# A change to a kernel

A Trainium2 kernel in raw Bass. Each change is traced through the code before it is run; then its result is given, and at the end why.

## The inputs

From the reference program:

~~~python
kernel_name = 'mk_cond_resid_d1_seqx_r4_3925ba'
_drawn_inputs = setup_inputs
def setup_inputs(seed: int=0):
    np.random.seed(seed)
    _w = jnp.asarray
    def _rec_inputs():
        import jax
        import jax.numpy as jnp
        _rk = jax.random.key(seed)
        x = -0.000125 + 0.9999 * jax.random.normal(jax.random.fold_in(_rk, 1), (64, 64, 256), jnp.float32)
        _lenS = 64 - jax.random.randint(jax.random.fold_in(_rk, 7), (64,), 0, max(1, 64 // 4) + 1, jnp.int32)
        _lenS2 = 64 - jax.random.randint(jax.random.fold_in(_rk, 8), (64,), 0, max(1, 64 // 4) + 1, jnp.int32)
        cond_512 = 0.0061147 + 1.02565 * jax.random.normal(jax.random.fold_in(_rk, 11), (64, 128), jnp.float32)
        return (x, cond_512)
    x, cond_512 = _rec_inputs()
    def _L0_cond_setup():
        import jax, jax.numpy as jnp
        import numpy as np
        B, S, D, H, C = (8, 1024, 256, 64, 128)
        INIT_RANGE = 0.01
        key = jax.random.key(seed)
        ks = jax.random.split(key, 6)
        return {'hidden_states': jax.random.normal(ks[0], (B, S, D), dtype=jnp.float32), 'conditions': jax.random.normal(ks[1], (B, C), dtype=jnp.float32), 'down_project': jax.random.normal(ks[2], (D, H), dtype=jnp.float32) * INIT_RANGE, 'down_gamma': jax.random.normal(ks[3], (C, H), dtype=jnp.float32), 'down_beta': jnp.zeros((C, H), dtype=jnp.float32), 'up_project': jax.random.normal(ks[4], (H, D), dtype=jnp.float32) * INIT_RANGE, 'up_gamma': jax.random.normal(ks[5], (C, D), dtype=jnp.float32), 'up_beta': jnp.zeros((C, D), dtype=jnp.float32)}
    _L0_cond_all = _L0_cond_setup()
    _L0_cond_in = {k: v for k, v in _L0_cond_all.items() if k in ('down_project', 'down_gamma', 'down_beta', 'up_project', 'up_gamma', 'up_beta')}
    del _L0_cond_all
    return {'x': x, 'cond_512': cond_512, 'L0_cond_down_project': _L0_cond_in['down_project'], 'L0_cond_down_gamma': _L0_cond_in['down_gamma'], 'L0_cond_down_beta': _L0_cond_in['down_beta'], 'L0_cond_up_project': _L0_cond_in['up_project'], 'L0_cond_up_gamma': _L0_cond_in['up_gamma'], 'L0_cond_up_beta': _L0_cond_in['up_beta']}
def setup_inputs(seed=0):
    import zlib
    import numpy as np
    out = dict(_drawn_inputs(seed))
    spreads = {'L0_cond_down_beta': (0.0, 0.1), 'L0_cond_up_beta': (0.0, 0.1)}
    factors = {'L0_cond_down_project': 2.7, 'L0_cond_down_gamma': 2.726, 'L0_cond_up_gamma': 2.7}
    for name, (base, spread) in spreads.items():
        noise = np.random.default_rng([zlib.crc32(name.encode()), seed]).standard_normal(out[name].shape)
        drawn = base * np.exp(spread * noise) if base else spread * noise
        out[name] = jnp.asarray(drawn.astype(out[name].dtype))
    for name, factor in factors.items():
        out[name] = (out[name] * factor).astype(out[name].dtype)
    return out
~~~

## The kernel

This version passes the check below.

~~~python
from contextlib import ExitStack
import concourse.bass as bass
from concourse import mybir
F32 = mybir.dt.float32
BF16 = mybir.dt.bfloat16
ALU = mybir.AluOpType
ACT = mybir.ActivationFunctionType
P = 128
B, S, D = 64, 64, 256
H, C = 64, 128
J = P // S
NQ = B // J
T = 4
NG = NQ // T
DC = D // P
NT = T * S
PARTS = 3
BH = B // 2
QH = NQ // 2
ACT_SLOTS = 4
W_SLOTS = 4
DVE_SUMS = 2
LAST_PIECES = ((0, 2), (2, 1), (3, 1))
WARM = (4, 2)
def adapter_kernel(nc, x, cond, down_project, down_gamma, down_beta,
                   up_project, up_gamma, up_beta, out):
    x_groups = x.rearrange("(g i j) s d -> g (j s) i d", i=T, j=J)
    out_groups = out.rearrange("(g i j) s d -> g (j s) i d", i=T, j=J)
    with ExitStack() as ctx:
        def sbuf(name, shape, dt=F32):
            return ctx.enter_context(nc.sbuf_tensor(name, shape, dt))
        def bank(name, dt=F32):
            return ctx.enter_context(nc.psum_tensor(name, [P, 512], dt))
        def sem(name):
            return ctx.enter_context(nc.semaphore(name))
        x_sb = sbuf("x_sb", [P, NG, T, D])
        out_sb = sbuf("out_sb", [P, NG, T, D])
        cond_sb = sbuf("cond_sb", [B, C])
        up_cond = sbuf("up_cond", [C, 2, D])
        down_cond = sbuf("down_cond", [C, 2, J, H])
        dp_sb = sbuf("dp_sb", [P, DC, H])
        up_sb = sbuf("up_sb", [P, 2, D])
        ident = sbuf("ident", [P, P])
        fold = sbuf("fold", [P, S])
        same_half = sbuf("same_half", [P, J, H])
        onehot = sbuf("onehot", [PARTS * BH, BH], BF16)
        spread = sbuf("spread", [PARTS * BH, BH, H], BF16)
        condT = sbuf("condT", [C, B])
        condT4 = sbuf("condT4", [C, PARTS + 1, BH])
        parts = sbuf("parts", [P, 2 * D], BF16)
        later_parts = sbuf("later_parts", [PARTS * BH, 2 * D], BF16)
        middle = sbuf("middle", [P, 2 * D], BF16)
        low = sbuf("low", [P, 2 * D], BF16)
        rest = sbuf("rest", [P, 2 * D])
        coef = sbuf("coef", [P, NG, 2, T])
        xT = sbuf("xT", [P, 2, DC, T, J, S])
        row_sum = sbuf("row_sum", [P, NG, T])
        sum_diag = sbuf("sum_diag", [P, 2, T, S])
        scaled = sbuf("scaled", [P, 2, 2, T, S])
        down_sum = sbuf("down_sum", [P, 2, T, S])
        act = sbuf("act", [P, ACT_SLOTS, T, P])
        w_mul = sbuf("w_mul", [P, W_SLOTS, 2 * D])
        w_add = sbuf("w_add", [P, W_SLOTS, 2 * D])
        w_up = sbuf("w_up", [P, NQ, D])
        xT_ps = [bank(f"xT_ps{c}") for c in range(DC)]
        down_ps = [bank(f"down_ps{n}") for n in range(2)]
        up_ps = [bank(f"up_ps{n}") for n in range(T // 2)]
        ug_ps = bank("ug_ps")
        ub_ps = bank("ub_ps")
        x_in = [sem(f"x_in{g}") for g in range(NG)]
        cond_in = sem("cond_in")
        up_cond_in = sem("up_cond_in")
        down_cond_in = sem("down_cond_in")
        dp_in = sem("dp_in")
        up_in = sem("up_in")
        out_done = sem("out_done")
        zeroed = sem("zeroed")
        ident_ready = sem("ident_ready")
        onehot_ready = sem("onehot_ready")
        fold_ready = sem("fold_ready")
        same_half_ready = sem("same_half_ready")
        spread_ready = sem("spread_ready")
        act_zeroed = sem("act_zeroed")
        condT_ps_ready = sem("condT_ps_ready")
        condT_ready = sem("condT_ready")
        coef_ps_ready = sem("coef_ps_ready")
        coef_ready = sem("coef_ready")
        rows_ps_ready = sem("rows_ps_ready")
        high_ready = sem("high_ready")
        rest_ready = sem("rest_ready")
        middle_ready = sem("middle_ready")
        middle0_ready = sem("middle0_ready")
        low0_ready = sem("low0_ready")
        low_ready = sem("low_ready")
        later_parts_in = sem("later_parts_in")
        xT_ps_ready = sem("xT_ps_ready")
        xT_ready = sem("xT_ready")
        dve_sums_ready = sem("dve_sums_ready")
        act_sums_ready = sem("act_sums_ready")
        sum_diag_ready = sem("sum_diag_ready")
        ugb_ps_ready = sem("ugb_ps_ready")
        w_mul_ready = sem("w_mul_ready")
        w_add_ready = sem("w_add_ready")
        w_up_ready = sem("w_up_ready")
        down_ps_ready = sem("down_ps_ready")
        scaled_ready = sem("scaled_ready")
        down_ready = sem("down_ready")
        act_ready = sem("act_ready")
        up_ps_ready = sem("up_ps_ready")
        out_ready = sem("out_ready")
        block = ctx.enter_context(nc.Block())
        STEPS = range(-2, NG + 1)
        @block.sync
        def _(sp):
            sp.dma_start(cond_sb[:, :], cond).then_inc(cond_in, 16)
            sp.dma_start(up_cond[:, 0, :], up_gamma).then_inc(up_cond_in, 16)
            sp.dma_start(x_sb[:, 0], x_groups[0]).then_inc(x_in[0], 16)
            for g in range(1, NG):
                sp.dma_start(x_sb[:, g], x_groups[g]).then_inc(x_in[g], 16)
                if g == 1:
                    sp.dma_start(dp_sb[:, :, :], down_project.rearrange("(c p) h -> p c h", p=P)).then_inc(dp_in, 16)
                    for k, src in enumerate((down_gamma, down_beta)):
                        sp.dma_start(down_cond[:, k], src.unsqueeze(1).to_broadcast([C, J, H])).then_inc(down_cond_in, 16)
                    for j in range(J):
                        sp.dma_start(up_sb[j * H:(j + 1) * H, :, :],
                                     up_project.unsqueeze(1).to_broadcast([H, 2, D])).then_inc(up_in, 16)
            last_block = slice(PARTS * BH, P)
            for part, (src, ready) in enumerate(((parts, high_ready), (middle, middle_ready), (low, low_ready))):
                sp.wait_ge(ready, 1)
                sp.dma_start(later_parts[part * BH:(part + 1) * BH, :], src[last_block, :]).then_inc(later_parts_in, 16)
            for g in range(NG - 1):
                sp.wait_ge(out_ready, 2 * (g + 1))
                sp.dma_start(out_groups[g], out_sb[:, g]).then_inc(out_done, 16)
            for n, (first, count) in enumerate(LAST_PIECES):
                sp.wait_ge(out_ready, 2 * (NG - 1) + first + count)
                tiles = slice(first, first + count)
                sp.dma_start(out_groups[NG - 1][:, tiles, :], out_sb[:, NG - 1, tiles, :]).then_inc(out_done, 16)
            sp.wait_ge(out_done, 16 * (NG - 1 + len(LAST_PIECES)))
        @block.gpsimd
        def _(pool):
            nc.gpsimd.memset(ident[:, :], 0.0).then_inc(zeroed, 1)
            pool.wait_ge(zeroed, 1)
            nc.gpsimd.affine_select(out=ident[:, :], in_=ident[:, :], compare_op=ALU.not_equal, fill=1.0,
                                    base=0, pattern=[[-1, P]], channel_multiplier=1).then_inc(ident_ready, 1)
            nc.gpsimd.memset(onehot[:, :], 0.0).then_inc(zeroed, 1)
            nc.gpsimd.memset(fold[:, :], 0.0).then_inc(zeroed, 1)
            pool.wait_ge(zeroed, 3)
            for part in range(PARTS):
                if part >= 1:
                    pool.wait_ge(onehot_ready, part)
                nc.gpsimd.affine_select(out=onehot[:, :], in_=onehot[:, :], compare_op=ALU.not_equal,
                                        fill=1.0, base=-BH * part, pattern=[[-1, BH]],
                                        channel_multiplier=1).then_inc(onehot_ready, 1)
            for j in range(J):
                if j >= 1:
                    pool.wait_ge(fold_ready, j)
                nc.gpsimd.affine_select(out=fold[:, :], in_=fold[:, :], compare_op=ALU.not_equal,
                                        fill=1.0, base=-S * j, pattern=[[-1, S]],
                                        channel_multiplier=1).then_inc(fold_ready, 1)
            nc.gpsimd.memset(act[:, :, :, :], 0.0).then_inc(act_zeroed, 1)
            def place_sums(g):
                pool.wait_ge(dve_sums_ready, g + 1)
                pool.wait_ge(act_sums_ready, (T - DVE_SUMS) * (g + 1))
                if g == 0:
                    pool.wait_ge(fold_ready, J)
                if g >= 2:
                    pool.wait_ge(down_ps_ready, g - 1)
                nc.gpsimd.tensor_tensor(sum_diag[:, g % 2], fold[:, :].unsqueeze(1).to_broadcast([P, T, S]),
                                        row_sum[:, g, :].unsqueeze(2).to_broadcast([P, T, S]),
                                        ALU.mult).then_inc(sum_diag_ready, 1)
            def add_w(n):
                pool.wait_ge(w_mul_ready, n + 1)
                pool.wait_ge(w_add_ready, n + 1)
                nc.gpsimd.tensor_tensor(w_up[:, 2 * n:2 * n + 2, :].rearrange("p q d -> p (q d)"),
                                        w_mul[:, n % W_SLOTS, :], w_add[:, n % W_SLOTS, :],
                                        ALU.add).then_inc(w_up_ready, 1)
            for s in STEPS:
                if s + 2 < NG:
                    place_sums(s + 2)
                if 0 <= s + 1 < NG:
                    add_w(2 * (s + 1))
                    add_w(2 * (s + 1) + 1)
        @block.scalar
        def _(act_e):
            act_e.dma_start(up_cond[:, 1, :], up_beta).then_inc(up_cond_in, 16)
            act_e.wait_ge(rows_ps_ready, 1)
            nc.scalar.activation(parts[:, :], ug_ps[:, :], ACT.Copy).then_inc(high_ready, 1)
            def middle_part():
                rows = slice(BH, 2 * BH)
                act_e.wait_ge(rest_ready, 1)
                nc.scalar.activation(parts[rows, :], rest[rows, :], ACT.Copy).then_inc(middle0_ready, 1)
            def move_xT(g):
                banks = up_ps if g == 0 else xT_ps
                for c in range(DC):
                    act_e.wait_ge(xT_ps_ready, DC * g + c + 1)
                    if c == 0 and g >= 2:
                        act_e.wait_ge(down_ps_ready, g - 1)
                    nc.scalar.activation(xT[:, g % 2, c].rearrange("p i j s -> p (i j s)"), banks[c][:, :],
                                         ACT.Copy).then_inc(xT_ready, 1)
                    if g == 0 and c == 0:
                        middle_part()
            def row_sums(g):
                act_e.wait_ge(x_in[g], 16)
                for i in range(DVE_SUMS, T):
                    nc.scalar.activation(out_sb[:, g, i, :], x_sb[:, g, i, :], ACT.Copy,
                                         accum_out=row_sum[:, g, i:i + 1]).then_inc(act_sums_ready, 1)
            def move_ub(n):
                act_e.wait_ge(ugb_ps_ready, n + 1)
                if n >= W_SLOTS:
                    act_e.wait_ge(w_up_ready, n - W_SLOTS + 1)
                nc.scalar.activation(w_add[:, n % W_SLOTS, :], ub_ps[:, :], ACT.Copy).then_inc(w_add_ready, 1)
            def relu(g):
                act_e.wait_ge(down_ready, g + 1)
                if g == 0:
                    act_e.wait_ge(act_zeroed, 1)
                if g >= ACT_SLOTS:
                    act_e.wait_ge(up_ps_ready, 2 * (g - ACT_SLOTS + 1))
                for j in range(J):
                    rows = slice(j * H, (j + 1) * H)
                    nc.scalar.activation(act[rows, g % ACT_SLOTS, :, j * S:(j + 1) * S],
                                         down_sum[rows, g % 2], ACT.Relu).then_inc(act_ready, 1)
            for s in STEPS:
                if s == 0:
                    move_ub(2)
                if s + 2 < NG:
                    move_xT(s + 2)
                if 0 <= s + 1 < NG and s != 0:
                    move_ub(2 * (s + 1))
                if 0 <= s < NG:
                    relu(s)
                if s == -2:
                    row_sums(0)
                if s == -1:
                    row_sums(1)
                if 0 <= s + 1 < NG:
                    move_ub(2 * (s + 1) + 1)
                if s >= -1 and s + 3 < NG:
                    row_sums(s + 3)
        @block.vector
        def _(dve):
            nc.vector.memset(same_half[:, :, :], 0.0).then_inc(same_half_ready, 1)
            dve.wait_ge(same_half_ready, 1)
            for j in range(J):
                nc.vector.memset(same_half[j * S:(j + 1) * S, j, :], 1.0).then_inc(same_half_ready, 1)
            dve.wait_ge(condT_ps_ready, 1)
            nc.vector.tensor_copy(condT4[:, 0:PARTS, :], xT_ps[0][:, 0:BH].unsqueeze(1).to_broadcast(
                [C, PARTS, BH])).then_inc(condT_ready, 1)
            nc.vector.tensor_copy(condT4[:, PARTS, :], xT_ps[0][:, BH:B]).then_inc(condT_ready, 1)
            nc.vector.tensor_copy(condT[:, :], xT_ps[0][:, 0:B]).then_inc(condT_ready, 1)
            dve.wait_ge(onehot_ready, PARTS)
            for k in range(2):
                cols = slice(k * BH // 2, (k + 1) * BH // 2)
                nc.vector.tensor_copy(spread[:, cols, :], onehot[:, cols].unsqueeze(2).to_broadcast(
                    [PARTS * BH, BH // 2, H])).then_inc(spread_ready, 1)
            def move_coef():
                dve.wait_ge(coef_ps_ready, 1)
                for k in range(2):
                    for j in range(J):
                        rows = slice(j * H, (j + 1) * H)
                        src = down_ps[1][rows, k * B:(k + 1) * B].rearrange("p (g i j) -> p g i j", i=T, j=J)
                        nc.vector.tensor_copy(coef[rows, :, k, :], src[:, :, :, j]).then_inc(coef_ready, 1)
            def lower_parts():
                block = [slice(k * BH, (k + 1) * BH) for k in range(4)]
                last_two = slice(2 * BH, 4 * BH)
                dve.wait_ge(high_ready, 1)
                nc.vector.tensor_tensor(rest[:, :], ug_ps[:, :], parts[:, :], ALU.subtract).then_inc(rest_ready, 1)
                dve.wait_ge(rest_ready, 1)
                nc.vector.tensor_copy(middle[last_two, :], rest[last_two, :]).then_inc(middle_ready, 1)
                dve.wait_ge(middle_ready, 1)
                for rows, dst, done in ((block[2], parts, low0_ready), (block[3], low, low_ready)):
                    nc.vector.tensor_tensor(dst[rows, :], rest[rows, :], middle[rows, :],
                                            ALU.subtract).then_inc(done, 1)
            def row_sums(g):
                dve.wait_ge(x_in[g], 16)
                nc.vector.tensor_reduce(row_sum[:, g, 0:DVE_SUMS], x_sb[:, g, 0:DVE_SUMS, :],
                                        mybir.AxisListType.X, ALU.add).then_inc(dve_sums_ready, 1)
            def multiply_w(n):
                dve.wait_ge(ugb_ps_ready, n + 1)
                if n == 0:
                    dve.wait_ge(up_in, 16 * J)
                if n >= W_SLOTS:
                    dve.wait_ge(w_up_ready, n - W_SLOTS + 1)
                nc.vector.tensor_tensor(w_mul[:, n % W_SLOTS, :], ug_ps[:, :],
                                        up_sb[:, :, :].rearrange("p k d -> p (k d)"), ALU.mult).then_inc(w_mul_ready, 1)
            def add_x(g):
                count, banks = (2, up_ps) if g < NG - 1 else (1, [ug_ps, ub_ps] + up_ps)
                for n in range(T // count):
                    dve.wait_ge(up_ps_ready, 2 * g + n + 1)
                    tiles = slice(count * n, count * (n + 1))
                    nc.vector.scalar_tensor_tensor(
                        out=out_sb[:, g, tiles, :].rearrange("p i d -> p (i d)"),
                        in0=x_sb[:, g, tiles, :].rearrange("p i d -> p (i d)"), scalar=2.0,
                        in1=banks[n][:, 0:count * D], op0=ALU.mult, op1=ALU.add).then_inc(out_ready, 1)
            def scale_down(g):
                dve.wait_ge(down_ps_ready, g + 1)
                if g == 0:
                    dve.wait_ge(coef_ready, 2 * J)
                factors = coef[:, g].rearrange("p k i -> p (k i)").unsqueeze(2).to_broadcast([P, 2 * T, S])
                nc.vector.tensor_tensor(scaled[:, g % 2].rearrange("p k i s -> p (k i) s"),
                                        down_ps[g % 2][:, :].rearrange("p (n s) -> p n s", s=S),
                                        factors, ALU.mult).then_inc(scaled_ready, 1)
                dve.wait_ge(scaled_ready, g + 1)
                if g >= 2:
                    dve.wait_ge(act_ready, J * (g - 1))
                nc.vector.tensor_tensor(down_sum[:, g % 2], scaled[:, g % 2, 0], scaled[:, g % 2, 1],
                                        ALU.add).then_inc(down_ready, 1)
            for s in STEPS:
                if s == -2:
                    row_sums(0)
                    lower_parts()
                    move_coef()
                if s == -1:
                    multiply_w(0)
                    row_sums(1)
                    multiply_w(1)
                    scale_down(0)
                    row_sums(2)
                if s >= 0:
                    if s == 0:
                        multiply_w(2)
                    if s + 1 < NG:
                        scale_down(s + 1)
                    if 1 <= s < NG - 1:
                        multiply_w(2 * (s + 1))
                    if s + 3 < NG:
                        row_sums(s + 3)
                    if s >= 1:
                        add_x(s - 1)
                    if s + 1 < NG:
                        multiply_w(2 * (s + 1) + 1)
        @block.tensor
        def _(pe):
            mm = nc.tensor.matmul
            pe.wait_ge(ident_ready, 1)
            def keep_warm(n):
                for _ in range(n):
                    mm(down_ps[0][:, 0:P], ident[:, :], ident[:, :], start=True, stop=True)
            keep_warm(WARM[0])
            pe.wait_ge(cond_in, 16)
            nc.tensor.transpose(xT_ps[0][:, 0:B], cond_sb[:, :], ident[0:B, 0:B]).then_inc(condT_ps_ready, 1)
            keep_warm(WARM[1])
            def coef_rows():
                pe.wait_ge(condT_ready, 3)
                pe.wait_ge(down_cond_in, 32)
                for k in range(2):
                    last = mm(down_ps[1][:, k * B:(k + 1) * B], down_cond[:, k].rearrange("p j h -> p (j h)"),
                              condT[:, :], start=True, stop=True)
                last.then_inc(coef_ps_ready, 1)
            def batch_rows():
                pe.wait_ge(condT_ready, 2)
                pe.wait_ge(up_cond_in, 32)
                mm(ug_ps[:, :], condT4[:, :, :].rearrange("p k b -> p (k b)"),
                   up_cond[:, :, :].rearrange("p k d -> p (k d)"), start=True, stop=True).then_inc(rows_ps_ready, 1)
            def transpose_x(g):
                banks = up_ps if g == 0 else xT_ps
                pe.wait_ge(x_in[g], 16)
                for c in range(DC):
                    if g >= 2:
                        pe.wait_ge(xT_ready, DC * (g - 1) + c + 1)
                    elif g == 1 and c == 0:
                        pe.wait_ge(condT_ready, 3)
                    for i in range(T):
                        last = nc.tensor.transpose(banks[c][:, i * P:(i + 1) * P],
                                                   x_sb[:, g, i, c * P:(c + 1) * P], ident[:, :])
                    last.then_inc(xT_ps_ready, 1)
            def spread_rows(n):
                if n == 0:
                    pe.wait_ge(middle0_ready, 1)
                    pe.wait_ge(low0_ready, 1)
                else:
                    pe.wait_ge(w_mul_ready, n)
                    pe.wait_ge(w_add_ready, n)
                if 2 * n == QH:
                    pe.wait_ge(later_parts_in, 16 * PARTS)
                if 2 * n < QH:
                    pe.wait_ge(spread_ready, 2 * J * n * 2 // BH + 1)
                for q in (2 * n, 2 * n + 1):
                    first = J * (q % QH)
                    pick = spread[:, first:first + J, :].rearrange("p b h -> p (b h)")
                    for k, rows in enumerate((ug_ps, ub_ps)):
                        last = mm(rows[:, (q % 2) * D:(q % 2 + 1) * D], pick,
                                  (parts if q < QH else later_parts)[0:PARTS * BH, k * D:(k + 1) * D],
                                  start=True, stop=True)
                last.then_inc(ugb_ps_ready, 1)
            def down(g):
                pe.wait_ge(xT_ready, DC * (g + 1))
                if g == 0:
                    pe.wait_ge(dp_in, 16)
                    pe.wait_ge(same_half_ready, 1 + J)
                if g == 1:
                    pe.wait_ge(coef_ready, 2 * J)
                if g >= 2:
                    pe.wait_ge(scaled_ready, g - 1)
                for c in range(DC):
                    for j in range(J):
                        mm(down_ps[g % 2][j * H:(j + 1) * H, 0:NT], dp_sb[:, c, :],
                           xT[:, g % 2, c, :, j, :], start=c == 0, stop=c == DC - 1)
                pe.wait_ge(sum_diag_ready, g + 1)
                mm(down_ps[g % 2][:, NT:2 * NT], same_half[:, :, :].rearrange("p j h -> p (j h)"),
                   sum_diag[:, g % 2].rearrange("p i s -> p (i s)"), start=True, stop=True).then_inc(down_ps_ready, 1)
            def up(g):
                pe.wait_ge(act_ready, J * (g + 1))
                count, banks = (2, up_ps) if g < NG - 1 else (1, [ug_ps, ub_ps] + up_ps)
                for n in range(T // count):
                    pe.wait_ge(w_up_ready, 2 * g + count * n // 2 + 1)
                    if g == 0 and n == 0:
                        pe.wait_ge(xT_ready, DC)
                    if g >= 1 and banks[n] in up_ps:
                        pe.wait_ge(out_ready, 2 * (g - 1) + up_ps.index(banks[n]) + 1)
                    if banks[n] is ug_ps:
                        pe.wait_ge(w_mul_ready, NQ // 2)
                    if banks[n] is ub_ps:
                        pe.wait_ge(w_add_ready, NQ // 2)
                    for i in range(count * n, count * (n + 1)):
                        last = mm(banks[n][:, (i % count) * D:(i % count + 1) * D], act[:, g % ACT_SLOTS, i, :],
                                  w_up[:, T * g + i, :], start=True, stop=True)
                    last.then_inc(up_ps_ready, 1)
            batch_rows()
            transpose_x(0)
            transpose_x(1)
            spread_rows(0)
            coef_rows()
            down(0)
            spread_rows(1)
            for s in range(NG + 1):
                if s + 1 < NG:
                    down(s + 1)
                if 1 <= s < NG - 2:
                    transpose_x(s + 2)
                if s + 1 < NG:
                    spread_rows(2 * (s + 1))
                if s == 0:
                    transpose_x(2)
                if s >= 1:
                    up(s - 1)
                if s + 1 < NG:
                    spread_rows(2 * (s + 1) + 1)
_INS = ['x', 'cond_512', 'L0_cond_down_project', 'L0_cond_down_gamma', 'L0_cond_down_beta',
        'L0_cond_up_project', 'L0_cond_up_gamma', 'L0_cond_up_beta']
def kernel(**inputs):
    import numpy as _np
    import concourse.bacc as _bacc
    from concourse import mybir as _mybir
    from concourse.bass_utils import run_bass_kernel_spmd as _run
    nc = _bacc.Bacc("TRN2", target_bir_lowering=False, num_devices=1)
    arrays, args = {}, []
    for name in _INS:
        a = _np.ascontiguousarray(inputs[name])
        arrays[f"in_{name}"] = a
        args.append(nc.dram_tensor(f"in_{name}", a.shape, _mybir.dt.from_np(a.dtype), kind="ExternalInput").ap())
    args.append(nc.dram_tensor("out_0", (B, S, D), F32, kind="ExternalOutput").ap())
    adapter_kernel(nc, *args)
    r = _run(nc, [arrays], core_ids=[0])
    return r.results[0]["out_0"]
~~~

## The check

Each version is built for the chip and then run in the instruction-level simulator with its race detector on. The run must end, and the outputs must be finite and agree with the reference within bounds. A version can fail by a data race, a semaphore race, a deadlock, NaN or inf, wrong values, a read of memory that it has not written, or a refusal by the build. The simulator fills memory that was never written with NaN and refuses most reads of bytes that still belong to an earlier tile.

## Change 1, to the kernel above

~~~diff
--- before.py
+++ after.py
@@ -17,6 +17,8 @@
 PARTS = 3
 BH = B // 2
 QH = NQ // 2
+SUM_ROWS = PARTS * T * J
+SPLIT_STEPS = 5
 ACT_SLOTS = 4
 W_SLOTS = 4
 DVE_SUMS = 2
@@ -41,8 +43,10 @@
         dp_sb = sbuf("dp_sb", [P, DC, H])
         up_sb = sbuf("up_sb", [P, 2, D])
         ident = sbuf("ident", [P, P])
-        fold = sbuf("fold", [P, S])
-        same_half = sbuf("same_half", [P, J, H])
+        fold = sbuf("fold", [P, S], BF16)
+        half_mask = sbuf("half_mask", [P, J])
+        sum_onehot = sbuf("sum_onehot", [SUM_ROWS, T * J], BF16)
+        sum_spread = sbuf("sum_spread", [SUM_ROWS, T * J, H], BF16)
         onehot = sbuf("onehot", [PARTS * BH, BH], BF16)
         spread = sbuf("spread", [PARTS * BH, BH, H], BF16)
         condT = sbuf("condT", [C, B])
@@ -55,7 +59,9 @@
         coef = sbuf("coef", [P, NG, 2, T])
         xT = sbuf("xT", [P, 2, DC, T, J, S])
         row_sum = sbuf("row_sum", [P, NG, T])
-        sum_diag = sbuf("sum_diag", [P, 2, T, S])
+        sum_left = sbuf("sum_left", [P, PARTS - 1, T * J])
+        sum_parts = sbuf("sum_parts", [P, 2, PARTS, T * J], BF16)
+        sumT = sbuf("sumT", [SUM_ROWS, 2, S], BF16)
         scaled = sbuf("scaled", [P, 2, 2, T, S])
         down_sum = sbuf("down_sum", [P, 2, T, S])
         act = sbuf("act", [P, ACT_SLOTS, T, P])
@@ -78,7 +84,9 @@
         ident_ready = sem("ident_ready")
         onehot_ready = sem("onehot_ready")
         fold_ready = sem("fold_ready")
-        same_half_ready = sem("same_half_ready")
+        half_mask_ready = sem("half_mask_ready")
+        sum_onehot_ready = sem("sum_onehot_ready")
+        sum_spread_ready = sem("sum_spread_ready")
         spread_ready = sem("spread_ready")
         act_zeroed = sem("act_zeroed")
         condT_ps_ready = sem("condT_ps_ready")
@@ -97,7 +105,9 @@
         xT_ready = sem("xT_ready")
         dve_sums_ready = sem("dve_sums_ready")
         act_sums_ready = sem("act_sums_ready")
-        sum_diag_ready = sem("sum_diag_ready")
+        sums_split = sem("sums_split")
+        sumT_ps_ready = sem("sumT_ps_ready")
+        sumT_ready = sem("sumT_ready")
         ugb_ps_ready = sem("ugb_ps_ready")
         w_mul_ready = sem("w_mul_ready")
         w_add_ready = sem("w_add_ready")
@@ -157,17 +167,38 @@
                 nc.gpsimd.affine_select(out=fold[:, :], in_=fold[:, :], compare_op=ALU.not_equal,
                                         fill=1.0, base=-S * j, pattern=[[-1, S]],
                                         channel_multiplier=1).then_inc(fold_ready, 1)
+            nc.gpsimd.memset(sum_onehot[:, :], 0.0).then_inc(sum_onehot_ready, 1)
+            for part in range(PARTS):
+                pool.wait_ge(sum_onehot_ready, part + 1)
+                nc.gpsimd.affine_select(out=sum_onehot[:, :], in_=sum_onehot[:, :], compare_op=ALU.not_equal,
+                                        fill=1.0, base=-T * J * part, pattern=[[-1, T * J]],
+                                        channel_multiplier=1).then_inc(sum_onehot_ready, 1)
+            pool.wait_ge(sum_onehot_ready, 1 + PARTS)
+            nc.gpsimd.tensor_copy(sum_spread[:, :, :], sum_onehot[:, :].unsqueeze(2).to_broadcast(
+                [SUM_ROWS, T * J, H])).then_inc(sum_spread_ready, 1)
             nc.gpsimd.memset(act[:, :, :, :], 0.0).then_inc(act_zeroed, 1)
-            def place_sums(g):
+            def split_sums(g):
                 pool.wait_ge(dve_sums_ready, g + 1)
                 pool.wait_ge(act_sums_ready, (T - DVE_SUMS) * (g + 1))
                 if g == 0:
-                    pool.wait_ge(fold_ready, J)
+                    pool.wait_ge(half_mask_ready, 1 + J)
+                if g >= 1:
+                    pool.wait_ge(sums_split, SPLIT_STEPS * g)
                 if g >= 2:
-                    pool.wait_ge(down_ps_ready, g - 1)
-                nc.gpsimd.tensor_tensor(sum_diag[:, g % 2], fold[:, :].unsqueeze(1).to_broadcast([P, T, S]),
-                                        row_sum[:, g, :].unsqueeze(2).to_broadcast([P, T, S]),
-                                        ALU.mult).then_inc(sum_diag_ready, 1)
+                    pool.wait_ge(sumT_ps_ready, g - 1)
+                high, mid, low_part = [sum_parts[:, g % 2, part] for part in range(PARTS)]
+                nc.gpsimd.tensor_tensor(sum_left[:, 0].rearrange("p (i j) -> p i j", j=J),
+                                        row_sum[:, g, :].unsqueeze(2).to_broadcast([P, T, J]),
+                                        half_mask[:, :].unsqueeze(1).to_broadcast([P, T, J]),
+                                        ALU.mult).then_inc(sums_split, 1)
+                pool.wait_ge(sums_split, SPLIT_STEPS * g + 1)
+                nc.gpsimd.tensor_copy(high, sum_left[:, 0]).then_inc(sums_split, 1)
+                pool.wait_ge(sums_split, SPLIT_STEPS * g + 2)
+                nc.gpsimd.tensor_tensor(sum_left[:, 1], sum_left[:, 0], high, ALU.subtract).then_inc(sums_split, 1)
+                pool.wait_ge(sums_split, SPLIT_STEPS * g + 3)
+                nc.gpsimd.tensor_copy(mid, sum_left[:, 1]).then_inc(sums_split, 1)
+                pool.wait_ge(sums_split, SPLIT_STEPS * g + 4)
+                nc.gpsimd.tensor_tensor(low_part, sum_left[:, 1], mid, ALU.subtract).then_inc(sums_split, 1)
             def add_w(n):
                 pool.wait_ge(w_mul_ready, n + 1)
                 pool.wait_ge(w_add_ready, n + 1)
@@ -175,10 +206,13 @@
                                         w_mul[:, n % W_SLOTS, :], w_add[:, n % W_SLOTS, :],
                                         ALU.add).then_inc(w_up_ready, 1)
             for s in STEPS:
-                if s + 2 < NG:
-                    place_sums(s + 2)
+                if s < 0:
+                    split_sums(s + 2)
                 if 0 <= s + 1 < NG:
                     add_w(2 * (s + 1))
+                if s >= -1 and s + 3 < NG:
+                    split_sums(s + 3)
+                if 0 <= s + 1 < NG:
                     add_w(2 * (s + 1) + 1)
         @block.scalar
         def _(act_e):
@@ -204,6 +238,12 @@
                 for i in range(DVE_SUMS, T):
                     nc.scalar.activation(out_sb[:, g, i, :], x_sb[:, g, i, :], ACT.Copy,
                                          accum_out=row_sum[:, g, i:i + 1]).then_inc(act_sums_ready, 1)
+            def move_sumT(g):
+                act_e.wait_ge(sumT_ps_ready, g + 1)
+                if g >= 2:
+                    act_e.wait_ge(down_ps_ready, g - 1)
+                nc.scalar.activation(sumT[:, g % 2], down_ps[g % 2][0:SUM_ROWS, NT:NT + S],
+                                     ACT.Copy).then_inc(sumT_ready, 1)
             def move_ub(n):
                 act_e.wait_ge(ugb_ps_ready, n + 1)
                 if n >= W_SLOTS:
@@ -232,16 +272,20 @@
                     row_sums(0)
                 if s == -1:
                     row_sums(1)
+                    move_sumT(0)
+                    move_sumT(1)
+                if 0 <= s and s + 2 < NG:
+                    move_sumT(s + 2)
                 if 0 <= s + 1 < NG:
                     move_ub(2 * (s + 1) + 1)
                 if s >= -1 and s + 3 < NG:
                     row_sums(s + 3)
         @block.vector
         def _(dve):
-            nc.vector.memset(same_half[:, :, :], 0.0).then_inc(same_half_ready, 1)
-            dve.wait_ge(same_half_ready, 1)
+            nc.vector.memset(half_mask[:, :], 0.0).then_inc(half_mask_ready, 1)
+            dve.wait_ge(half_mask_ready, 1)
             for j in range(J):
-                nc.vector.memset(same_half[j * S:(j + 1) * S, j, :], 1.0).then_inc(same_half_ready, 1)
+                nc.vector.memset(half_mask[j * S:(j + 1) * S, j:j + 1], 1.0).then_inc(half_mask_ready, 1)
             dve.wait_ge(condT_ps_ready, 1)
             nc.vector.tensor_copy(condT4[:, 0:PARTS, :], xT_ps[0][:, 0:BH].unsqueeze(1).to_broadcast(
                 [C, PARTS, BH])).then_inc(condT_ready, 1)
@@ -386,7 +430,6 @@
                 pe.wait_ge(xT_ready, DC * (g + 1))
                 if g == 0:
                     pe.wait_ge(dp_in, 16)
-                    pe.wait_ge(same_half_ready, 1 + J)
                 if g == 1:
                     pe.wait_ge(coef_ready, 2 * J)
                 if g >= 2:
@@ -395,9 +438,25 @@
                     for j in range(J):
                         mm(down_ps[g % 2][j * H:(j + 1) * H, 0:NT], dp_sb[:, c, :],
                            xT[:, g % 2, c, :, j, :], start=c == 0, stop=c == DC - 1)
-                pe.wait_ge(sum_diag_ready, g + 1)
-                mm(down_ps[g % 2][:, NT:2 * NT], same_half[:, :, :].rearrange("p j h -> p (j h)"),
-                   sum_diag[:, g % 2].rearrange("p i s -> p (i s)"), start=True, stop=True).then_inc(down_ps_ready, 1)
+            def transpose_sums(g):
+                pe.wait_ge(sums_split, SPLIT_STEPS * (g + 1))
+                if g == 0:
+                    pe.wait_ge(fold_ready, J)
+                if g == 1:
+                    pe.wait_ge(coef_ready, 2 * J)
+                if g >= 2:
+                    pe.wait_ge(scaled_ready, g - 1)
+                mm(down_ps[g % 2][0:SUM_ROWS, NT:NT + S], sum_parts[:, g % 2].rearrange("p a b -> p (a b)"),
+                   fold[:, :], start=True, stop=True).then_inc(sumT_ps_ready, 1)
+            def spread_sums(g):
+                pe.wait_ge(sumT_ready, g + 1)
+                if g == 0:
+                    pe.wait_ge(sum_spread_ready, 1)
+                for i in range(T):
+                    last = mm(down_ps[g % 2][:, NT + i * S:NT + (i + 1) * S],
+                              sum_spread[:, i * J:(i + 1) * J, :].rearrange("p j h -> p (j h)"),
+                              sumT[:, g % 2], start=True, stop=True)
+                last.then_inc(down_ps_ready, 1)
             def up(g):
                 pe.wait_ge(act_ready, J * (g + 1))
                 count, banks = (2, up_ps) if g < NG - 1 else (1, [ug_ps, ub_ps] + up_ps)
@@ -421,10 +480,16 @@
             spread_rows(0)
             coef_rows()
             down(0)
+            transpose_sums(0)
             spread_rows(1)
+            spread_sums(0)
+            transpose_sums(1)
             for s in range(NG + 1):
                 if s + 1 < NG:
                     down(s + 1)
+                    spread_sums(s + 1)
+                if s + 2 < NG:
+                    transpose_sums(s + 2)
                 if 1 <= s < NG - 2:
                     transpose_x(s + 2)
                 if s + 1 < NG:
~~~

### Trace

1. Hunks in order.
 - Constants: `SUM_ROWS` = 3·4·2 = 24, `SPLIT_STEPS` = 5.
 - Buffers: `fold` becomes BF16. `same_half` gives way to `half_mask` [128,2], and `sum_onehot` [24,8] and `sum_spread` [24,8,64] arrive. `sum_diag` gives way to `sum_left`, `sum_parts` [128,2,3,8] and `sumT` [24,2,64].
 - Semaphores: `half_mask_ready`, `sum_onehot_ready`, `sum_spread_ready`, `sums_split`, `sumT_ps_ready`, `sumT_ready`.
 - Pool: builds the one-hot and its spread; `place_sums` becomes `split_sums`, and its loop is reordered.
 - Scalar: `move_sumT` reads `down_ps[g % 2][0:24, 256:320]` into `sumT`.
 - Vector: memsets for `half_mask`.
 - Tensor: `down` loses its last matmul; `transpose_sums` and `spread_sums` are added and placed in the schedule.

2. Is the arithmetic the same? `sum_left[:,0][p, 2i+j]` is `row_sum[p,i]` in half j and 0 in the other. High, mid and low are BF16 pieces; row r = 8·part + 2i + j. The first matmul gives `out[r,s]` = sum over p of `parts[p,r]*fold[p,s]`, where only p = s and p = 64+s count, so it is one nonzero BF16 value plus zero. Copying that to a BF16 `sumT` loses nothing. `spread_sums(i)` picks rows 2i+j, 8+2i+j and 16+2i+j for output partition j·64+h, which adds high, mid and low. Columns 256+64i to 320+64i then hold the old result. Values close.

3. Are the constants written before use? `sum_onehot_ready` counts memset 1, then each select waits 1, 2, 3 and leaves 2, 3, 4; the copy waits 4. The select on part fills p = k + 8·part, inside 24 rows. `spread_sums(0)` waits `sum_spread_ready` 1. `half_mask_ready` ends at 3 and `split_sums(0)` waits 3. `fold_ready` 2 moves to `transpose_sums(0)`. No wait on `same_half_ready` or `sum_diag_ready` remains.

4. Are the new operands legal? Every Pool operand is SBUF, so the rule that GpSimd cannot touch PSUM is kept. Both new matmuls pair BF16 with BF16 and write fp32 PSUM, starting at partition 0. ScalarE may read PSUM and write SBUF. The new buffers add little space: `sum_spread` is 1024 bytes per partition, while `sum_diag` alone returned 2048.

5. Are the Pool's own steps ordered? In group g the waits are 5g, then 5g+1 to 5g+4, each met only by the Pool's own preceding increments. For g=2, `sum_parts[:,0]` is rewritten after `sumT_ps_ready` 1, so the matmul of g=0 has read it. `sum_left` is reused after 5g. For g=7, 35 and then 36 to 39; the tensor engine waits 40. These close.

6. Is there a cycle at the start? The tensor engine runs `down(0)`, `transpose_sums(0)` (5 from the Pool, fed by both `row_sums(0)`), `spread_rows(1)` (`w_mul_ready` 1, `w_add_ready` 1), `spread_sums(0)` (`sumT_ready` 1), `transpose_sums(1)` (10, `coef_ready` 4). The scalar engine at s=-1 runs `move_xT(1)`, `move_ub(0)`, `row_sums(1)`, `move_sumT(0)`, `move_sumT(1)`, `move_ub(1)`, `row_sums(2)`. `split_sums(1)` needs only `row_sums(1)` of both engines, which come before anything that waits on it. No cycle.

7. A middle trip, s=1: `transpose_sums(3)` needs 20, from `split_sums(3)` at Pool s=0. That needs `dve_sums_ready` 4 (vector s=0, after `scale_down(1)`) and `act_sums_ready` 8 (scalar end of s=0, after `move_ub(3)`, which `spread_rows(3)` at tensor s=0 feeds). All precede. The last: `transpose_sums(7)`, `move_sumT(7)` at s=5, `split_sums(7)` at s=4, `spread_sums(7)` at s=6. Counts agree, and there is no deadlock.

8. Is `sumT` safe? `move_sumT(2)` rewrites slot 0 after `down_ps_ready` 1, incremented by the last matmul of `spread_sums(0)`. `spread_sums(g)` overwrites columns 256:320 only after `sumT_ready` g+1, so the copy is done. Closes.

9. Do `start=True` flags destroy a partial sum? The accumulating chain in `down(g)`, c=0 then c=1, is uninterrupted on the tensor queue. The Trainium skill's page "PSUM — Partial Sum Buffer" says that a first matmul clears bits, not data, and the finished columns 0:256 are never added to later. Closes.

10. Who else touches the bank while `move_sumT(g)` reads it? For g=1 the tensor order is `transpose_sums(1)`, then at s=0 `down(1)`, then `spread_sums(1)`. `down(1)` writes `down_ps[1][j*H:(j+1)*H, 0:NT]`, the same bank as the read of `down_ps[1][0:24, 256:320]`. Its waits are `xT_ready` 4 and `coef_ready` 4. `xT_ready` 4 comes from `move_xT(1)`, which stands before `move_sumT(1)` on the scalar queue. Nothing there waits for `sumT_ready` 2; that wait is in `spread_sums(1)`, after `down(1)`.

11. Does an earlier wait order them indirectly? `spread_sums(0)` waits `sumT_ready` 1, which covers `move_sumT(0)` only. `move_sumT(1)` itself waits `sumT_ps_ready` 2, raised by the tensor instruction immediately before `down(1)`. So the read becomes ready just as the eight-pass of writes begins: more exactly four matmuls of 256 columns (c=0,1 by j=0,1), correcting that count. The j=0 matmuls write partitions 0–63, which contain the read's partitions 0–23. Bytes are disjoint, but bank and quadrant 0 are shared.

12. Do later groups escape? For g=3, `transpose_sums(3)` at s=1 is followed by `transpose_x(3)`, `spread_rows(4)`, `up(0)`, `spread_rows(5)`, then `down(3)`. `spread_rows(5)` waits `w_add_ready` 5, which is `move_ub(4)`; the scalar order is `move_xT(3)`, `move_ub(4)`, `relu(1)`, `move_sumT(3)`. Both that and `xT_ready` 8 precede `move_sumT(3)`. So the pair is unordered there too, with more time between. Group 0 is safe: `down(0)` comes before `transpose_sums(0)` and `spread_sums(0)` waits.

13. Does sharing a bank without sharing bytes matter? The Trainium skill's "PSUM — Partial Sum Buffer" says that a TensorE write and a ScalarE read in the same bank and 32-partition quadrant collide even at disjoint columns, with a hardware error and wrong reads, and that semaphores should guard by bank and quadrant. By contrast `transpose_sums(1)` waits `coef_ready` 4 although columns 256:320 miss the coefficients in 0:128, so the vector engine's read of that bank is guarded. The scalar read has no such guard.

14. Weighing: values, counts, operands and first writes all close. The fault is the unordered pair of `move_sumT(1)` reading `down_ps[1]` and `down(1)` writing it, met first and close in time; groups 2 to 7 repeat it. The remaining doubt is whether the detector judges PSUM by bank or by bytes, since the bytes are disjoint. The forecast is a data race in the form of a PSUM bank conflict.

Verdict before the run: it fails with a data race (chance of passing: 24 in 100).

### Result

The version failed with a data race.

~~~text
PsumBankConflict: PSUM bank conflict (core 0): Activation READ(down_ps1) and the earlier PE WRITE(down_ps1) both use PSUM bank 3, partitions 0-31, and nothing orders them: the earlier instruction is PE instruction #47 and engine Activation is only synchronized with PE instructions through #44.
Prior Instruction I-686 :  PE Matmult out=[dt.float32@down_ps1_set:[[512, 64], [1, 256]]] in=[dt.float32@xT_set+1536:[[2048, 128], [128, 4], [1, 64]], dt.float32@dp_sb_set+64:[[128, 128], [1, 64]]] start_tensor_calc=False stop_tensor_calc=True tile_size=(128, 64) tile_position=(0, 0) 
Current Instruction I-314 : ACT Activation wait:S[sumT_ps_ready]>=2 out=[dt.bfloat16@sumT_set+64:[[128, 24], [1, 64]]] in=[dt.float32@down_ps1_set+256:[[512, 24], [1, 64]], 0, 1, 0] func=ActivationFunctionType.Copy  update:S[sumT_ready]++1
~~~

## Trying a fix

Step 10 found it: the PE write at `xT_set+1536`, `dp_sb_set+64` is `down(1)` at c=1, j=0, and the Activation read at `down_ps1_set+256` is `move_sumT(1)`. Step 12 covers later groups. `down(g)` needs the `sumT_ready` wait before its first matmul.

~~~diff
--- before.py
+++ after.py
@@ -429,4 +429,6 @@
             def down(g):
                 pe.wait_ge(xT_ready, DC * (g + 1))
+                if g >= 1:
+                    pe.wait_ge(sumT_ready, g + 1)
                 if g == 0:
                     pe.wait_ge(dp_in, 16)
~~~

For g from 1 to 7 the read of `move_sumT(g)` now ends before `down(g)` writes its bank. `spread_sums(g)` already made this wait directly after `down(g)`, which raises no semaphore, so the earlier wait can add no cycle. Group 0 must stay exempt, because its `down(0)` precedes `transpose_sums(0)`. Other readers of both banks are guarded by `coef_ready` and `scaled_ready`. What remains is a fault hidden behind the first, in the split values or the Pool counts. Chance of passing: 90 in 100.

The patched version passed the check.

The pass confirms that the added wait orders the reported pair and that the forecast's doubt about a hidden fault did not come true under the check; the patched version was not run on a chip. It cures the fault. It gives up the overlap of `down(g)` with `move_sumT(g)` for g from 1 to 7. Group 0 needs no such wait, since `down(0)` writes before the read of `move_sumT(0)`, and `spread_sums(0)` already waits for that read.

## Why change 1 failed

The message states the deciding rule: both instructions use the same bank and partitions, "and nothing orders them".

The old `down` had no PSUM reader between its matmuls: `scale_down` reads after `down_ps_ready`, and `scaled_ready` guards the reuse.

A chip would be harmed where the two overlap: the Trainium skill's page "PSUM — Partial Sum Buffer" measured a TensorE write against a ScalarE read at disjoint columns as a collision with error 1004 and mostly wrong reads.

The trace in hindsight. Steps 10 and 11 decided it, with the pair and the missing wait; step 13 gave the bank and quadrant rule.

Step 6 is false where it says that `split_sums(1)` "needs only `row_sums(1)` of both engines": it also waits `sums_split` 5, raised by `split_sums(0)` ahead of it on the Pool queue, and `dve_sums_ready` and `act_sums_ready` counts that include group 0. Its finding of no cycle stands, and the patched version ran to the end.

The result settles step 14's doubt: the detector judges by bank and partitions, although the bytes are disjoint. Groups 2 to 7, which steps 12 and 14 named, were not reported, since the run stopped at group 1. By the code they lacked the wait too, and the `g >= 1` wait of the patched version covers them.

To carry over. When a change puts a ScalarE or VectorE read of a PSUM bank between two TensorE writes to that bank, check that the next write in the same 32-partition quadrant is ordered after the read, by a wait on its semaphore or through a chain of waits, even when the columns are disjoint.
